# A change to a kernel

A Trainium2 kernel in Tile for eight cores. Each change is traced through the code before it is run; then its result is given, and at the end why.

## The inputs

From the reference program:

~~~python
kernel_name = 'mk_vit_tower_d1_tok_img768_r4_71fe2c'
~~~

The reference program's inputs, by name, type and shape, before any split over the cores:

~~~text
x: bfloat16 [16, 3, 128, 128]
L0_tok_patch_w: bfloat16 [192, 3, 16, 16]
L0_tok_patch_b: bfloat16 [192]
L0_tok_ln_g: bfloat16 [192]
L0_tok_ln_b: bfloat16 [192]
L0_tok_qkv_w: bfloat16 [192, 576]
L0_tok_qkv_b: bfloat16 [576]
L0_tok_proj_w: bfloat16 [192, 192]
L0_tok_proj_b: bfloat16 [192]
L0_tok_ff1_w: bfloat16 [192, 768]
L0_tok_ff1_b: bfloat16 [768]
L0_tok_ff2_w: bfloat16 [768, 192]
L0_tok_ff2_b: bfloat16 [192]
L0_attn_w_in: bfloat16 [576, 192]
L0_attn_w_out: bfloat16 [192, 192]
L0_ffn_w_fc: bfloat16 [768, 192]
L0_ffn_b_fc: bfloat16 [768]
L0_ffn_w_proj: bfloat16 [192, 768]
L0_ffn_b_proj: bfloat16 [192]
L0_ffn_alpha_e: bfloat16 [3]
L0_ffn_alpha_r: bfloat16 [3]
~~~

## The kernel

This version passes the check below.

~~~python
import numpy as np
from concourse import mybir
import concourse.bass as bass
F32 = mybir.dt.float32
BF = mybir.dt.bfloat16
F16 = mybir.dt.float16
I16 = mybir.dt.int16
ALU = mybir.AluOpType
ACT = mybir.ActivationFunctionType
AX = mybir.AxisListType
ET = mybir.EngineType
MAGIC = 12582912.0
O16 = 1536.0
D = 192
FF = 768
NLE = "natural_log_exp_and_others"
def input_shard_spec():
    return {"x": (("core_a", "core_b", "hbm"), None, None, None)}
def _tables():
    c = np.zeros((128, D + 6), np.float32)
    pos = np.arange(64, dtype=np.float32)[:, None]
    i = np.arange(D // 2, dtype=np.float32)[None, :]
    ang = pos / np.power(np.float32(10000.0), 2.0 * i / D)
    pe = np.zeros((64, D), np.float32)
    pe[:, 0::2] = np.sin(ang)
    pe[:, 1::2] = np.cos(ang)
    c[:64, :D] = pe
    c[64:, :D] = pe
    par = (np.arange(128) // 16) % 2
    o = D
    for q in range(2):
        m = (par == q).astype(np.float32)
        c[:, o + q] = m
        c[:, o + 2 + q] = -O16 * m
    c[:, o + 4] = 1e-5
    b = np.zeros((128, 32 + FF), np.float32)
    b[:64, 0:16] = 1.0
    b[64:, 16:32] = 1.0
    for j in range(3):
        for t in range(2):
            for p in range(2):
                u = 2 * j + t
                b[4 * j + 2 * t + p, 32 + u * 128 + p * 64 : 32 + u * 128 + p * 64 + 64] = -1.0
    m = np.zeros((128, D + FF), np.float32)
    h = np.arange(FF)
    e = np.arange(D)
    for base in (0, 32):
        for a, E in enumerate((96, 144, 192)):
            for k, R in enumerate((2, 3, 4)):
                r = base + a * 3 + k
                m[r, :D] = e < E
                m[r, D:] = h < R * E
    return c, b, m
def kernel(tc, ins, outs):
    nc = tc.nc
    with tc.manual_schedule(engines={ET.PE, ET.Activation, ET.DVE, ET.Pool}):
        _body(tc, nc, ins, outs[0])
def _body(tc, nc, ins, out):
    V, S, P, T, SY = nc.vector, nc.scalar, nc.gpsimd, nc.tensor, nc.sync
    cn, bn, mn = _tables()
    bfnp = mybir.dt.np(BF)
    ctab = nc.inline_tensor(cn, name="ctab")
    btab = nc.inline_tensor(bn.astype(bfnp), name="btab")
    mtab = nc.inline_tensor(mn.astype(bfnp), name="mtab")
    with (
        tc.sbuf_pool(name="w", bufs=1) as wp,
        tc.sbuf_pool(name="act", bufs=1) as ap,
        tc.psum_pool(name="psS", bufs=3) as psS,
        tc.psum_pool(name="psH", bufs=2) as psH,
        tc.psum_pool(name="psD", bufs=1) as psD,
        tc.psum_pool(name="psA", bufs=2) as psA,
    ):
        def sb(shape, dt, name):
            return ap.tile(list(shape), dt, name=name)
        def wt(shape, dt, name):
            return wp.tile(list(shape), dt, name=name)
        def pa(shape, dt=F32):
            return psA.tile(list(shape), dt, name="pa", tag="pa")
        def ph(shape=(128, 512), dt=F32):
            return psH.tile(list(shape), dt, name="hp", tag="hp")
        def pq():
            return [psS.tile([128, 512], F32, name="sp", tag="sp") for _ in range(3)]
        def ph2():
            ts = [ph(), ph()]
            return ts, (lambda u: ts[u // 3][:, (u % 3) * 128 : (u % 3) * 128 + 128])
        def flat(t_):
            return t_.rearrange("p a b -> p (a b)")
        def mm(o_, l, r, first, last=True):
            T.matmul(o_, lhsT=l, rhs=r, start=first, stop=last, skip_group_check=True)
        recvs = {}
        for k, n in (("c1", 2), ("cv", 2), ("c2", 3), ("c3", 1), ("c4", 2), ("c5", 2)):
            recvs[k] = sb([128, 32, n], F32, "recv_" + k)
        recv6 = sb([96, 8, 12], F32, "recv6")
        recv7 = sb([96, 8, 4], F32, "recv7")
        gath = sb([128, 2, 4, D], BF, "gath")
        X = wt([96, 8, 128], BF, "X")
        SY.dma_start(out=X[:], in_=ins["x"].rearrange("b c (g r) w -> (b c g) r w", r=8))
        idb = wt([128, 128], BF, "idb")
        pwn = [wt([96, FF], BF, f"pwn{t}") for t in range(2)]
        for t in range(2):
            (P if t else S).dma_start(out=pwn[t][:], in_=ins["L0_tok_patch_w"][t * 96 : t * 96 + 96].rearrange("p c h w -> p (c h w)"))
        S.preload_act_table_set(NLE)
        rows = wt([1, 2048], BF, "rows")
        P.dma_start(out=rows[0:1, 0:D], in_=ins["L0_tok_patch_b"][:].unsqueeze(0))
        P.memset(idb[:], 1.0)
        P.affine_select(idb[:], idb[:], [[-1, 128]], ALU.is_equal, 0.0, base=0, channel_multiplier=1)
        prm = wt([96, 96], BF, "prm")
        for b in range(2):
            P.tensor_copy(prm[:].rearrange("p (c u b h) -> p b c u h", c=3, u=2, b=2)[:, b],
                          idb[0:96, 48 * b : 48 * b + 48].rearrange("p (c h u) -> p c u h", c=3, u=2))
        off = {"patch_b": 0}
        pos = D
        def vec(pre, k):
            return ins["L0_" + pre + k][:].unsqueeze(0)
        def rowload(pre, k):
            nonlocal pos
            n = ins["L0_" + pre + k].shape[0]
            P.dma_start(out=rows[0:1, pos : pos + n], in_=vec(pre, k))
            off[k] = pos
            pos += n
        def row(k, a=0, n=None):
            return rows[0:1, off[k] + a : off[k] + a + n]
        def load(eng, src, shape, name, dt=BF):
            t_ = wt(shape, dt, name)
            eng.dma_start(out=t_[0 : src.shape[0]] if src.shape[0] != shape[0] else t_[:], in_=src)
            return t_
        def wsrc(key, pat, p):
            return ins[key].rearrange(pat, p=p)
        g_t = load(SY, ins["L0_tok_ln_g"][:].unsqueeze(0).to_broadcast([128, D]), [128, D], "g_t")
        lb_t = load(SY, ins["L0_tok_ln_b"][:].unsqueeze(0).to_broadcast([128, D]), [128, D], "lb_t")
        ct = load(SY, ctab[:], [128, cn.shape[1]], "ct", F32)
        ff1w = load(SY, wsrc("L0_tok_ff1_w", "(t p) f -> p t f", 96), [97, 2, FF], "ff1w")
        ff2w = load(SY, wsrc("L0_tok_ff2_w", "(t p) f -> p t f", 128), [128, 6, D], "ff2w")
        qkvw = load(SY, wsrc("L0_tok_qkv_w", "(t p) f -> p t f", 96), [97, 2, 3 * D], "qkvw")
        win = load(SY, wsrc("L0_attn_w_in", "(p t) f -> p t f", 96), [96, 6, D], "win")
        mt = load(SY, mtab[:], [128, mn.shape[1]], "mt")
        bt = load(SY, btab[:], [128, bn.shape[1]], "bt")
        wout = load(SY, wsrc("L0_attn_w_out", "(p t) f -> p t f", 96), [96, 2, D], "wout")
        projw = load(SY, wsrc("L0_tok_proj_w", "(t p) f -> p t f", 96), [97, 2, D], "projw")
        wfc = load(SY, wsrc("L0_ffn_w_fc", "(p t) f -> p t f", 128), [128, 6, D], "wfc")
        wpr = load(SY, wsrc("L0_ffn_w_proj", "(t p) f -> p t f", 96), [96, 2, FF], "wpr")
        P.dma_start(out=ff1w[96:97, 1, :], in_=vec("tok_", "ff1_b"))
        rowload("tok_", "ff2_b")
        P.dma_start(out=qkvw[96:97, 1, :], in_=vec("tok_", "qkv_b"))
        rowload("ffn_", "alpha_e")
        rowload("ffn_", "alpha_r")
        P.dma_start(out=projw[96:97, 1, :], in_=vec("tok_", "proj_b"))
        bfc = load(P, ins["L0_ffn_b_fc"].rearrange("(p t) -> p t", p=128), [128, 6], "bfc")
        rowload("ffn_", "b_proj")
        idf_t = wt([128, 128], F32, "idf")
        idf = idf_t[:]
        pe_t = ct[:, 0:D]
        o = D
        m01 = [ct[0:96, o + q : o + q + 1] for q in range(2)]
        mO = [ct[0:96, o + 2 + q : o + 3 + q] for q in range(2)]
        eps = ct[:, o + 4 : o + 5]
        oblk = bt[:, 0:32]
        dum = wt([128, 512], BF, "dum")
        V.memset(dum[:], 1.0)
        ones = wt([1, 128], BF, "ones")
        V.memset(ones[:], 1.0)
        vbd1 = sb([128, 2, D], BF, "vbd1")
        V.memset(vbd1[:], 0.0)
        vbd2 = sb([128, 2, D], BF, "vbd2")
        V.memset(vbd2[:], 0.0)
        cneg = wt([128, 128], F16, "cneg")
        V.memset(cneg[:], -O16)
        cneg_b = wt([128, 64], BF, "cneg_b")
        V.memset(cneg_b[:], -128.0)
        arow = wt([1, 128], F32, "arow")
        V.memset(arow[:], 0.0)
        one1 = wt([1, 1], F32, "one1")
        V.memset(one1[:], 1.0)
        ones64 = wt([128, 1], BF, "ones64")
        V.memset(ones64[:], 1.0)
        xt_tiles = {}
        for name in ("x0T", "yT", "c1T", "x1T", "zT", "z3T"):
            xt_tiles[name] = [sb([96, 128], BF, name + "0"), sb([97, 128], BF, name + "1")]
            if name != "zT":
                V.memset(xt_tiles[name][1][96:97, :], 1.0)
        nbig = wt([128, 1], F32, "nbig")
        V.memset(nbig[:], -1e30)
        mx = sb([128, 4], F32, "mx")
        V.memset(mx[:], 0.0)
        am4 = sb([128, 2], F32, "am4")
        V.memset(am4[:], 0.0)
        am5 = sb([128, 2], F32, "am5")
        V.memset(am5[:], 0.0)
        dps = psD.tile([128, 512], F32, name="dps")
        def warm(n, cols=512):
            for _ in range(n):
                T.matmul(dps[:, 0:cols], lhsT=dum[:, 0:128], rhs=dum[:, 0:cols], start=True, stop=True, skip_group_check=True)
        def copy_round(o_, src, scale, off_):
            S.activation(o_, src, ACT.Copy, bias=off_, scale=scale)
        def rstd_of(var, n, name):
            p = var.shape[0]
            ln_ = sb([p, n], F32, name + "_l")
            S.activation(ln_[:], var, ACT.Ln, bias=eps[0:p])
            rs = sb([p, n], F32, name + "_rs")
            S.activation(rs[:], ln_[:], ACT.Exp, scale=-0.5)
            return rs
        def ln_stats(src, name):
            st = sb([128, 6], F32, name + "_st")
            V.bn_stats(st[:], src)
            mv = sb([128, 2], F32, name + "_mv")
            V.bn_aggr(mv[:], st[:])
            return mv, rstd_of(mv[:, 1:2], 1, name)
        warm(3)
        pwT = [wt([128, 6, 96], BF, f"pwT{t}") for t in range(2)]
        XT = wt([128, 96, 8], BF, "XT")
        xp = pq()[0][:, 0:D]
        def pw_T(t, evac):
            tp = pa([128, 6, 96], BF)
            for k in range(6):
                T.transpose(tp[:, k, :], pwn[t][:, k * 128 : k * 128 + 128], idb[0:96, 0:96])
            evac(pwT[t][:], tp[:])
        Xw = X[:].rearrange("p r (w q) -> p w r q", q=16)
        Xp = []
        for i, (w0, nw, f) in enumerate(((0, 4, V.tensor_copy), (4, 2, S.copy), (6, 2, V.tensor_copy))):
            t_ = wt([96, nw, 8, 16], BF, f"Xp{i}")
            f(t_[:], Xw[:, w0 : w0 + nw])
            Xp += [t_[:, k].rearrange("p r q -> p (r q)") for k in range(nw)]
        for i in range(2):
            tp = ph([128, 4, 96])
            for w in range(4):
                mm(tp[:, w, :], Xp[4 * i + w], prm[:], w == 0)
            V.tensor_copy(XT[:, :, 4 * i : 4 * i + 4], tp[:].rearrange("p w n -> p n w"))
        pw_T(0, S.copy)
        pw_T(1, V.tensor_copy)
        mm(xp, ones[:], row("patch_b", 0, D), True, False)
        for t in range(2):
            for k in range(6):
                mm(xp[:, t * 96 : t * 96 + 96], XT[:, 16 * k : 16 * k + 16].rearrange("p n w -> p (n w)"), pwT[t][:, k, :], False, k == 5)
        bpe = wt([128, D], F32, "bpe")
        V.tensor_tensor(bpe[:], lb_t[:], pe_t, ALU.add)
        mv, rs = ln_stats(xp, "ln1")
        S.preload_act_table(ACT.Gelu_apprx_tanh)
        xg = sb([128, D], F32, "xg")
        V.scalar_tensor_tensor(xg[:], xp, mv[:, 0:1], g_t[:], ALU.subtract, ALU.mult)
        x0b = sb([128, D], BF, "x0b")
        V.scalar_tensor_tensor(x0b[:], xg[:], rs[:], bpe[:], ALU.mult, ALU.add)
        def evac2(src, name, split=True):
            o_ = xt_tiles[name]
            V.tensor_copy(o_[0][:], src[0][:])
            (S.copy if split else V.tensor_copy)(o_[1][0:96, :], src[1][:])
            return o_
        def transpose_bf(src, name, split=True):
            tp = [pa([96, 128], BF) for t in range(2)]
            for t in range(2):
                T.transpose(tp[t][:], src[:, t * 96 : t * 96 + 96], idb[:])
            return evac2(tp, name, split)
        def ff_hidden(xT, w1, name):
            ts, at = ph2()
            hT = sb([128, 6, 128], BF, name)
            for f in range(6):
                fs = slice(f * 128, f * 128 + 128)
                for kk in range(2):
                    mm(at(f), w1[0 : 96 + kk, kk, fs], xT[kk][:], f % 3 == 0 and kk == 0, kk == 1)
            for i in range(2):
                S.activation(flat(hT[:, 3 * i : 3 * i + 3, :]), ts[i][:, 0:384], ACT.Gelu_apprx_tanh)
            return hT
        V.tensor_copy(idf, idb[:])
        warm(4)
        x0T = transpose_bf(x0b, "x0T", False)
        warm(1)
        h0 = ff_hidden(x0T, ff1w, "h0")
        warm(1)
        S.preload_act_table_set(NLE)
        idh = wt([128, 128], F16, "idh")
        P.tensor_copy(idh[:], idb[:])
        cmx = ph
        def colmax(col, p, name):
            ps = cmx()[:, 0:128]
            T.transpose(ps[:, 0:p], col.to_broadcast([p, 128]), idf[0:p, 0:p])
            o_ = sb([128, 1], F32, name)
            jk = sb([128, p], F32, name + "_jk")
            V.tensor_scalar(jk[:], ps[:, 0:p], 1.0 / 127.0, 1e-8 / 127.0, ALU.mult, ALU.max, accum_out=o_[:])
            return o_
        ae = row("alpha_e", 0, 3).unsqueeze(2).to_broadcast([1, 3, 3])
        ar = row("alpha_r", 0, 3).unsqueeze(1).to_broadcast([1, 3, 3])
        wcol = [sb([96, 1], F32, f"wcol{i}") for i in range(2)]
        V.tensor_reduce(wcol[0][:], win[:], AX.XY, ALU.max, apply_absolute_value=True)
        for base in (0, 32):
            V.tensor_tensor(arow[:, base : base + 9].rearrange("p (a b) -> p a b", b=3), ae, ar, ALU.mult)
        yp = [pa([96, 128]) for t in range(2)]
        for t in range(2):
            mm(yp[t][:], row("ff2_b", t * 96, 96), ones[:], True, False)
        for f in range(6):
            if f == 3:
                swi = colmax(wcol[0][:], 96, "swi")
                iwi = sb([128, 1], F32, "iwi")
                V.reciprocal(iwi[:], swi[:])
                wq = sb([96, 6, D], F16, "wq")
                P.tensor_scalar(wq[:], win[:], iwi[0:96], O16, ALU.mult, ALU.add)
            for t in range(2):
                mm(yp[t][:], ff2w[:, f, t * 96 : t * 96 + 96], h0[:, f, :], False, f == 5)
        yT = evac2(yp, "yT", split=False)
        def headcols(w, t, par):
            return w[:, t, 2 * D : 3 * D].rearrange("p (h r d) -> p h r d", r=2, d=16)[:, :, par, :]
        def qkv_mms(xT, w, biased):
            qk = [ph([96, 2, 128]), ph([96, 2, 128])]
            vp = pa([128, 2, 96])
            kn = [96, 97 if biased else 96]
            for i in (1, 0):
                for t in range(2):
                    for kk in range(2):
                        mm(qk[i][:, t, :], w[0 : kn[kk], kk, i * D + t * 96 : i * D + t * 96 + 96], xT[kk][0 : kn[kk], :],
                           t == 0 and kk == 0, kk == 1)
            for par in range(2):
                for b in range(2):
                    for kk in range(2):
                        mm(vp[64 * par : 64 * par + 64, b, :], xT[kk][0 : kn[kk], b * 64 : b * 64 + 64],
                           headcols(w, kk, par)[0 : kn[kk]], b == 0 and kk == 0, kk == 1)
            return qk[0], qk[1], vp
        def scores(qT, kbd, more=None):
            sp = pq()
            for j in range(3):
                js = slice(32 * j, 32 * j + 32)
                for t in range(2):
                    for b in range(2):
                        T.matmul(sp[j][64 * b : 64 * b + 64, t * 128 : t * 128 + 128], lhsT=qT[js, t, b * 64 : b * 64 + 64],
                                 rhs=kbd[js, t, b].rearrange("p r k -> p (r k)"), start=t == 0, stop=True, skip_group_check=True)
                if more:
                    more(sp, j)
            return sp
        def av_j(cp, aT, vbd, j, first=True, last=True):
            for t in range(2):
                for b in range(2):
                    hp_ = 3 * t + j
                    T.matmul(cp[t][32 * j : 32 * j + 32, b * 64 : b * 64 + 64],
                             lhsT=vbd[:, b, hp_ * 32 : hp_ * 32 + 32],
                             rhs=aT(2 * j + t, b),
                             start=(first and b == 0), stop=last, skip_group_check=True)
        def av(cp, aT, vbd, first=True, last=True):
            for j in range(3):
                av_j(cp, aT, vbd, j, first, last)
        def vview(t_, par):
            return t_[64 * par : 64 * par + 64].rearrange("p b (h r d) -> p b h r d", r=2, d=16)[:, :, :, par, :]
        wqT = wt([96, 2, 3 * D], BF, "wqT")
        def wq_half(kk):
            tp = ph([96, 6, 96], F16)
            for t in range(6):
                T.transpose(tp[:, t, :], wq[:, t, kk * 96 : kk * 96 + 96], idh[0:96, 0:96])
            copy_round(wqT[:, kk, :].rearrange("p (e t) -> p t e", t=6), tp[:], 1.0, -O16)
        qp, kp, vp = qkv_mms(yT, qkvw, True)
        acp = pa([128, 1])
        mm(acp[:], arow[:], one1[:], True)
        kb1 = sb([96, 2, 2, 2, 64], BF, "kb1")
        kb1v = kb1[:].rearrange("p t b r k -> p (t b) r k")
        kv4 = kp[:].rearrange("p t (b k) -> p (t b) k", b=2)
        qT1 = sb([96, 2, 128], BF, "qT1")
        S.copy(qT1[:], qp[:])
        for par in range(2):
            V.tensor_scalar(kb1v[:, :, par, :], kv4, m01[par], None, ALU.mult)
        for par in range(2):
            S.copy(vview(vbd1, par), vp[64 * par : 64 * par + 64].rearrange("p b (h d) -> p b h d", d=16))
        wq_half(0)
        def transposed(sp, j):
            for t in range(2):
                for b in range(2):
                    js = slice(32 * j, 32 * j + 32)
                    c0 = 256 + t * 128 + b * 64
                    mm(sp[j][:, c0 : c0 + 64], kb1[js, t, b].rearrange("p r k -> p (r k)"), qT1[js, t, b * 64 : b * 64 + 64], False)
        sp1 = scores(qT1, kb1, transposed)
        nm1 = sb([128, 12], BF, "nm1")
        for j in range(3):
            V.tensor_reduce(nm1[:, 4 * j : 4 * j + 4], sp1[j][:, 0:256].rearrange("p (u k) -> p u k", k=64), AX.X, ALU.max)
        nmp = pa([12, 128], BF)
        T.transpose(nmp[:], nm1[:], idb[:])
        nmT = sb([12, 128], BF, "nmT")
        V.tensor_copy(nmT[:], nmp[:])
        acol = wt([128, 1], F32, "acol")
        V.tensor_copy(acol[:], acp[:])
        warm(1)
        for u in range(6):
            j, t = u // 2, u % 2
            mm(sp1[j][:, 256 + t * 128 : 384 + t * 128], bt[0:12, 32 + u * 128 : 160 + u * 128], nmT[:], False)
        flw = sb([128, 2], F32, "flw")
        V.tensor_scalar(flw[:], iwi[:].to_broadcast([128, 2]), 1e-8 / 127.0, None, ALU.mult)
        fk = sb([128, 1], F32, "fk")
        V.tensor_scalar(fk[:], iwi[:], iwi[:], 4e-8 / 127.0, ALU.mult, ALU.mult)
        sw2 = sb([128, 1], F32, "sw2")
        V.tensor_scalar(sw2[:], swi[:], swi[:], 0.25, ALU.mult, ALU.mult)
        flv = sb([128, 2], F32, "flv")
        V.memset(flv[:, 0:1], 1e-8 / 127.0)
        V.tensor_copy(flv[:, 1:2], flw[:, 0:1])
        aT1 = [sb([128, 2, 128], BF, f"aT1{i}") for i in range(3)]
        for i in range(3):
            S.activation(flat(aT1[i][:]), sp1[i][:, 256:512], ACT.Exp, scale=0.25)
        ahi = wt([128, 1], BF, "ahi")
        V.tensor_copy(ahi[:], acol[:])
        V.tensor_reduce(wcol[1][:], wout[:], AX.XY, ALU.max, apply_absolute_value=True)
        V.tensor_tensor(acol[32:64], acol[32:64], ahi[32:64], ALU.subtract)
        mo = wt([128, FF], BF, "mo")
        V.tensor_scalar(mo[:], mt[:, D:], acol[:], None, ALU.mult)
        dn1 = ph([96, 2, 128])
        cp1 = [pa([96, 128]) for t in range(2)]
        for j in range(3):
            for t in range(2):
                mm(dn1[32 * j : 32 * j + 32, t, :], oblk, aT1[j][:, t, :], t == 0)
            av_j(cp1, lambda u, b: aT1[u // 2][:, u % 2, b * 64 : b * 64 + 64], vbd1, j)
        rd1 = sb([96, 2, 128], F32, "rd1")
        S.activation(rd1[:], dn1[:], ACT.Ln)
        S.activation(rd1[:], rd1[:], ACT.Exp, scale=-1.0)
        S.preload_act_table(ACT.Gelu_apprx_tanh)
        x0 = sb([128, D], F32, "x0")
        V.scalar_tensor_tensor(x0[:], xg[:], rs[:], bpe[:], ALU.mult, ALU.add)
        w0m = wt([128, 6, D + 1], BF, "w0m")
        w1m = wt([96, 2, FF], BF, "w1m")
        mo6 = mo[:].rearrange("k (p t) -> k t p", t=6)
        def w0_mask(ps, g):
            for i in range(2):
                mm(ps[:, i * D : i * D + D], mo6[:, 2 * g + i, :], mt[:, 0:D], i == 0, True)
                mm(ps[:, 384 + i : 385 + i], mo6[:, 2 * g + i, :], ones64[:], False, True)
        def w0_mul(ps, g):
            gs = slice(2 * g, 2 * g + 2)
            V.tensor_tensor(w0m[:, gs, 0:D], wfc[:, gs, :], ps[:, 0:384].rearrange("p (a b) -> p a b", a=2), ALU.mult)
            V.tensor_tensor(w0m[:, gs, D], bfc[:, gs], ps[:, 384:386], ALU.mult)
        def w1_mask(ps, t, hh):
            mm(ps[0:96, 0:384], mt[:, t * 96 : t * 96 + 96], mo[:, hh * 384 : hh * 384 + 384], True)
        def w1_mul(ps, t, hh):
            hs = slice(hh * 384, hh * 384 + 384)
            V.tensor_tensor(w1m[:, t, hs], wpr[:, t, hs], ps[0:96, 0:384], ALU.mult)
        def w1_ev(ps, t, hh):
            hs = slice(hh * 384, hh * 384 + 384)
            msk = wt([96, 384], F32, f"msk{t}{hh}")
            S.copy(msk[:], ps[0:96, 0:384])
            P.tensor_tensor(w1m[:, t, hs], wpr[:, t, hs], msk[:], ALU.mult)
        w0T = wt([97, 2, FF], BF, "w0T")
        def w0_T(tp, t):
            n = 96 + t
            for f in range(6):
                T.transpose(tp[0:n, f, :], w0m[:, f, t * 96 : t * 96 + n], idb[:])
            S.copy(w0T[0:n, t, :].rearrange("p (e t) -> p t e", t=6), tp[0:n])
        w1T = wt([128, 6, D], BF, "w1T")
        def w1_T(tp, g):
            for f3 in range(3):
                f = g * 3 + f3
                for t in range(2):
                    T.transpose(tp[:, f3, t * 96 : t * 96 + 96], w1m[:, t, f * 128 : f * 128 + 128], idb[0:96, 0:96])
            S.copy(w1T[:, g * 3 : g * 3 + 3, :], tp[:])
        ps3 = pq()
        for g in range(3):
            w0_mask(ps3[g], g)
        c1T = xt_tiles["c1T"]
        for t in range(2):
            V.tensor_tensor(c1T[t][0:96, :], cp1[t][:], rd1[:, t, :], ALU.mult)
        xt_ = [pa([96, 128]) for t in range(2)]
        for t in range(2):
            mm(xt_[t][:], idb[0:96, 0:96], x0T[t][0:96, :], True, False)
            for kk in range(2):
                mm(xt_[t][:], projw[0 : 96 + kk, kk, t * 96 : t * 96 + 96], c1T[kk][:], False, kk == 1)
        x1T = evac2(xt_, "x1T", split=False)
        warm(1)
        h1 = ff_hidden(x1T, ff1w, "h1")
        S.preload_act_table_set(NLE)
        x1p = pa([128, D])
        for kk in range(2):
            mm(x1p[:], c1T[kk][:], projw[0 : 96 + kk, kk, :], kk == 0, kk == 1)
        x1 = sb([128, D], F32, "x1")
        V.tensor_tensor(x1[:], x1p[:], x0[:], ALU.add)
        for g in range(3):
            w0_mul(ps3[g], g)
        x2p = pa([128, D])
        mm(x2p[:], ones[:], row("ff2_b", 0, D), True, False)
        for f in range(6):
            mm(x2p[:], h1[:, f, :], ff2w[:, f, :], False, f == 5)
        wq_half(1)
        x2 = sb([128, D], F32, "x2")
        V.tensor_tensor(x2[:], x2p[:], x1[:], ALU.add)
        b1s = wt([1, D], BF, "b1s")
        bufs = [r[:] for r in recvs.values()] + [recv6[:], recv7[:], gath[:]]
        with tc.collective(replica_groups=[list(range(8))], shared_outs=bufs, sems=10) as cc:
            sems = list(cc.sems)
            def quad(cols, dst):
                n = dst.shape[1]
                V.tensor_reduce(dst, cols.unsqueeze(2).to_broadcast([128, n, 32]), AX.X, ALU.max, apply_transpose=True)
            def send(q, key):
                rv, n = recvs[key], q.shape[1]
                sem = sems.pop(0)
                src = q[0::32].unsqueeze(1).to_broadcast([4, 128, n])
                inc = cc.remote_dma_broadcast_einops(rv[:].rearrange("p (r a) n -> p r a n", a=4), src,
                                                     remote_sem=sem, repeat="R a p n -> S p R a n")
                g_ = sb([128, n if key in ("c1", "cv") else 1], F32, key + "_g")
                waited = []
                def recv(floor, cols=(0,)):
                    if not waited:
                        cc.wait_inc(sem, inc, acquire=[rv[:]])
                    waited.append(1)
                    for i in cols:
                        src = rv[:, :, i] if key in ("c1", "cv") else rv[:].rearrange("p x n -> p (x n)")
                        jk = sb([128, src.shape[1]], F32, f"{key}_jk{i}")
                        V.tensor_scalar(jk[:], src, 1.0 / 127.0, floor[:, i : i + 1], ALU.mult, ALU.max, accum_out=g_[:, i : i + 1])
                    return g_
                return recv
            def inv(g_, key):
                iv = sb([128, g_.shape[1]], F32, key + "_iv")
                V.reciprocal(iv[:], g_[:])
                return g_, iv
            def i16(t_):
                v = t_.bitcast(I16)
                if len(v.shape) == 2:
                    return v.rearrange("p (d z) -> p d z", z=2)[:, :, 0]
                return v.rearrange("p n (d z) -> p n d z", z=2)[:, :, :, 0]
            mv2, rs2 = ln_stats(x2[:], "ln2")
            swo = colmax(wcol[1][:], 96, "swo")
            iwo = sb([128, 1], F32, "iwo")
            V.reciprocal(iwo[:], swo[:])
            ps3 = pq()
            for t in range(2):
                w1_mask(ps3[t], t, 0)
            w1_mul(ps3[0], 0, 0)
            warm(3)
            zb = sb([128, D], BF, "zb")
            V.tensor_scalar(zb[:], x2[:], mv2[:, 0:1], rs2[:], ALU.subtract, ALU.mult)
            zT = transpose_bf(zb, "zT")
            z = sb([128, D], F32, "z")
            V.tensor_scalar(z[:], x2[:], mv2[:, 0:1], rs2[:], ALU.subtract, ALU.mult)
            qp, kp, vp = qkv_mms(zT, wqT, False)
            V.tensor_reduce(mx[0:96, 1:2], kp[:], AX.XY, ALU.max, apply_absolute_value=True)
            V.tensor_reduce(mx[0:96, 0:1], qp[:], AX.XY, ALU.max, apply_absolute_value=True)
            q1 = sb([128, 2], F32, "q1")
            quad(mx[:, 0:2], q1[:])
            rcv = send(q1[:], "c1")
            w1_ev(ps3[1], 1, 0)
            V.tensor_reduce(mx[:, 3:4], vp[:], AX.XY, ALU.max, apply_absolute_value=True)
            V.tensor_reduce(mx[:, 2:3], z[:], AX.X, ALU.max, apply_absolute_value=True)
            qv = sb([128, 2], F32, "qv")
            quad(mx[:, 2:4], qv[:])
            rcvv = send(qv[:], "cv")
            wo = sb([96, 2, D], F16, "wo")
            copy_round(wo[:], wout[:], iwo[0:96], O16)
            woT = wt([96, 2, D], F16, "woT")
            tp = pa([96, 2, 2, 96], F16)
            for kk in range(2):
                for t in range(2):
                    T.transpose(tp[:, kk, t, :], wo[:, t, kk * 96 : kk * 96 + 96], idh[0:96, 0:96])
            g1 = rcv(flw, (0, 1))
            i1 = sb([128, 2], F32, "i1")
            V.reciprocal(i1[:], g1[:])
            tq = sb([96, 2, 128], F16, "tq")
            copy_round(tq[:], qp[:], i1[0:96, 0:1], O16)
            tk = sb([96, 2, 128], F16, "tk")
            V.tensor_scalar(tk[:], kp[:], i1[0:96, 1:2], O16, ALU.mult, ALU.add)
            qb2 = sb([96, 2, 128], BF, "qb2")
            copy_round(qb2[:], tq[:], 1.0, -O16)
            gv = rcvv(flv, (1,))
            kb2 = sb([96, 2, 2, 2, 64], BF, "kb2")
            kb2v = kb2[:].rearrange("p t b r k -> p (t b) r k")
            tkv = tk[:].rearrange("p t (b k) -> p (t b) k", b=2)
            for par in range(2):
                V.tensor_scalar(kb2v[:, :, par, :], tkv, -O16, m01[par], ALU.add, ALU.mult)
            sp2 = scores(qb2, kb2)
            iv1 = sb([128, 2], F32, "iv1")
            V.reciprocal(iv1[:, 1:2], gv[:, 1:2])
            sqk = sb([128, 1], F32, "sqk")
            V.tensor_scalar(sqk[:], g1[:, 0:1], g1[:, 1:2], sw2[:], ALU.mult, ALU.mult)
            fl2 = sb([128, 1], F32, "fl2")
            V.tensor_scalar(fl2[:], i1[:, 0:1], i1[:, 1:2], fk[:], ALU.mult, ALU.mult)
            tv = sb([128, 2, 96], F16, "tv")
            copy_round(tv[:], vp[:], iv1[:, 1:2], O16)
            for par in range(2):
                copy_round(vview(vbd2, par), tv[64 * par : 64 * par + 64].rearrange("p b (h d) -> p b h d", d=16), 1.0, -O16)
            copy_round(woT[:].rearrange("p k (e t) -> p k t e", t=2), tp[:], 1.0, -O16)
            am = sb([128, 3], F32, "am")
            for j in range(3):
                V.tensor_reduce(am[:, j : j + 1], sp2[j][:, 0:256], AX.X, ALU.max, apply_absolute_value=True)
            q2 = sb([128, 3], F32, "q2")
            quad(am[:], q2[:])
            rcv = send(q2[:], "c2")
            nm2 = sb([128, 12], F32, "nm2")
            for j in range(3):
                V.tensor_reduce(nm2[:, 4 * j : 4 * j + 4], sp2[j][:, 0:256].rearrange("p (u k) -> p u k", k=64), AX.X, ALU.max, negate=True)
            w0_T(ph([97, 6, 128], BF), 0)
            warm(3)
            w0_T(ph([97, 6, 128], BF), 1)
            warm(4)
            g2, i2 = inv(rcv(fl2), "c2")
            cm = sb([128, 12], F32, "cm")
            V.tensor_scalar(cm[:], nm2[:], i2[:], MAGIC, ALU.mult, ALU.add)
            se = sb([128, 1], F32, "se")
            t2 = sb([128, 12, 64], F32, "t2")
            e2 = sb([128, 12, 64], F32, "e2")
            s2 = sb([128, 12], F32, "s2")
            for j in range(3):
                js = slice(4 * j, 4 * j + 4)
                V.scalar_tensor_tensor(t2[:, js, :], sp2[j][:, 0:256].rearrange("p (u k) -> p u k", k=64), i2[:],
                                       cm[:, js].unsqueeze(2).to_broadcast([128, 4, 64]), ALU.mult, ALU.add)
                if j == 0:
                    V.tensor_tensor(se[:], g2[:], sqk[:], ALU.mult)
                S.activation(e2[:, js, :], i16(t2[:, js, :]), ACT.Exp, scale=se[:])
            for j in range(3):
                js = slice(4 * j, 4 * j + 4)
                V.reduce_sum(s2[:, js], e2[:, js, :], axis=AX.X)
            am3 = sb([128, 1], F32, "am3")
            V.tensor_reduce(am3[:], s2[:], AX.X, ALU.min, negate=True)
            q3 = sb([128, 1], F32, "q3")
            quad(am3[:], q3[:])
            rcv = send(q3[:], "c3")
            r2 = sb([128, 12], F32, "r2")
            V.reciprocal(r2[:], s2[:])
            p2 = [sb([128, 4, 64], F16, f"p2{j}") for j in range(3)]
            warm(4)
            ps3 = pq()
            for t in range(2):
                w1_mask(ps3[t], t, 1)
            mm(ps3[2][0:1, 0:D], mo[:, 0:1], mt[:, 0:D], True)
            cp2 = [pa([96, 128]) for t in range(2)]
            av(cp2, lambda u, b: cneg_b[:, 0:64], vbd2, True, False)
            pTs = [ph([128, 512], F16), ph([128, 512], F16)]
            pT = lambda u: pTs[u // 3][:, (u % 3) * 128 : (u % 3) * 128 + 128]
            for j in (2, 0, 1):
                js = slice(4 * j, 4 * j + 4)
                (P if j == 2 else V).tensor_tensor(p2[j][:], e2[:, js, :], r2[:, js].unsqueeze(2).to_broadcast([128, 4, 64]), ALU.mult)
            for j in range(3):
                for t in range(2):
                    T.transpose(pT(2 * j + t), flat(p2[j][:, 2 * t : 2 * t + 2, :]), idh[:])
            warm(1)
            g3 = rcv(nbig)
            i3 = sb([128, 1], F32, "i3")
            V.tensor_scalar_mul(i3[:], g3[:], -127.0 * 127.0)
            aT2 = [sb([128, 3, 128], BF, f"aT2{i}") for i in range(2)]
            copy_round(flat(aT2[0][:]), pTs[0][:, 0:384], i3[:], 128.0)
            V.tensor_scalar(flat(aT2[1][:]), pTs[1][:, 0:384], i3[:], 128.0, ALU.mult, ALU.add)
            av(cp2, lambda u, b: aT2[u // 3][:, u % 3, b * 64 : b * 64 + 64], vbd2, False, True)
            for t in range(2):
                V.tensor_reduce(am4[0:96, t : t + 1], cp2[t][:], AX.X, ALU.max, apply_absolute_value=True)
            q4 = sb([128, 2], F32, "q4")
            quad(am4[:], q4[:])
            rcv = send(q4[:], "c4")
            rcvv(flv, (0,))
            V.reciprocal(iv1[:, 0:1], gv[:, 0:1])
            s4v = sb([128, 1], F32, "s4v")
            V.tensor_tensor(s4v[:], gv[:, 1:2], swi[:], ALU.mult)
            fv = sb([128, 1], F32, "fv")
            V.tensor_tensor(fv[:], iv1[:, 1:2], flw[:, 0:1], ALU.mult)
            sa = sb([128, 1], F32, "sa")
            V.reciprocal(sa[:], i3[:])
            sav = sb([128, 1], F32, "sav")
            V.tensor_tensor(sav[:], sa[:], s4v[:], ALU.mult)
            fl4 = sb([128, 1], F32, "fl4")
            V.tensor_tensor(fl4[:], fv[:], i3[:], ALU.mult)
            yq = [ph([96, 128]) for t in range(2)]
            for t in range(2):
                for kk in range(2):
                    mm(yq[t][:], woT[:, kk, t * 96 : t * 96 + 96], cneg[0:96, :], kk == 0, False)
            warm(3)
            zh = sb([128, D], F16, "zh")
            V.tensor_scalar(zh[:], z[:], iv1[:, 0:1], O16, ALU.mult, ALU.add)
            g4, i4 = inv(rcv(fl4), "c4")
            cq = [sb([96, 128], F16, f"cq{t}") for t in range(2)]
            V.tensor_scalar(cq[0][:], cp2[0][:], i4[0:96], O16, ALU.mult, ALU.add)
            copy_round(cq[1][:], cp2[1][:], i4[0:96], O16)
            for kk in range(2):
                for t in range(2):
                    mm(yq[t][:], woT[:, kk, t * 96 : t * 96 + 96], cq[kk][:], False, kk == 1)
            scw = sb([128, 1], F32, "scw")
            V.scalar_tensor_tensor(scw[:], g4[:], sav[:], swo[:], ALU.mult, ALU.mult)
            fl5 = sb([128, 1], F32, "fl5")
            V.tensor_scalar(fl5[:], i4[:], fl4[:], iwo[:], ALU.mult, ALU.mult)
            for t in range(2):
                V.tensor_reduce(am5[0:96, t : t + 1], yq[t][:], AX.X, ALU.max, apply_absolute_value=True)
            q5 = sb([128, 2], F32, "q5")
            quad(am5[:], q5[:])
            rcv = send(q5[:], "c5")
            zs = sb([96, 2, 128], F32, "zs")
            ztp = pa([96, 2, 128], F16)
            for t in range(2):
                T.transpose(ztp[:, t, :], zh[:, t * 96 : t * 96 + 96], idh[:])
            w1_T(pa([128, 3, D], BF), 0)
            warm(4)
            V.tensor_scalar(zs[:], ztp[:], -O16, gv[0:96, 0:1], ALU.add, ALU.mult)
            w1_mul(ps3[0], 0, 1)
            g5, i5 = inv(rcv(fl5), "c5")
            ty = [sb([96, 128], F32, f"ty{t}") for t in range(2)]
            sy = sb([128, 1], F32, "sy")
            V.tensor_tensor(sy[:], g5[:], scw[:], ALU.mult)
            V.tensor_scalar(ty[0][:], yq[0][:], i5[0:96], MAGIC, ALU.mult, ALU.add)
            copy_round(ty[1][:], yq[1][:], i5[0:96], MAGIC)
            r = sb([96, 2, 128], F32, "r")
            st6 = sb([96, 2, 6], F32, "st6")
            st7 = sb([96, 2, 2], F32, "st7")
            for t in range(2):
                V.scalar_tensor_tensor(r[:, t], i16(ty[t][:]), sy[0:96], zs[:, t], ALU.mult, ALU.add)
            for t in range(2):
                V.bn_stats(st6[:, t, :], r[:, t, :])
            sem6, sem7 = sems.pop(0), sems.pop(0)
            inc6 = cc.remote_dma_broadcast_einops(recv6[:], st6[:].rearrange("p t s -> p (t s)"), remote_sem=sem6, repeat="R p f -> S p R f")
            V.tensor_reduce(st7[:, :, 0], r[:], AX.X, ALU.max)
            V.tensor_reduce(st7[:, :, 1], r[:], AX.X, ALU.min, negate=True)
            inc7 = cc.remote_dma_broadcast_einops(recv7[:], st7[:].rearrange("p t s -> p (t s)"), remote_sem=sem7, repeat="R p f -> S p R f")
            w1_ev(ps3[1], 1, 1)
            warm(4)
            cc.wait_inc(sem6, inc6, acquire=[recv6[:]])
            rv6 = recv6[:].rearrange("p r (t s) -> p r t s", s=6)
            mv6 = sb([96, 2, 2], F32, "mv6")
            for t in range(2):
                V.bn_aggr(mv6[:, t, :], rv6[:, :, t, :])
            rs6 = rstd_of(mv6[:, :, 1], 2, "rs6")
            cc.wait_inc(sem7, inc7, acquire=[recv7[:]])
            ext = sb([96, 2, 2], F32, "ext")
            V.tensor_reduce(ext[:], recv7[:].rearrange("p r (t s) -> p t s r", s=2), AX.X, ALU.max)
            dv = sb([96, 2, 2], F32, "dv")
            V.tensor_tensor(dv[:, :, 0], ext[:, :, 0], mv6[:, :, 0], ALU.subtract)
            V.tensor_tensor(dv[:, :, 1], ext[:, :, 1], mv6[:, :, 0], ALU.add)
            dd = sb([96, 2], F32, "dd")
            V.tensor_reduce(dd[:], dv[:], AX.X, ALU.max)
            dm = sb([96, 2], F32, "dm")
            V.tensor_tensor(dm[:], dd[:], rs6[:], ALU.mult)
            dx = sb([96, 1], F32, "dx")
            V.tensor_reduce(dx[:], dm[:], AX.X, ALU.max)
            rn = [sb([96, 128], F32, f"rn{t}") for t in range(2)]
            for t in range(2):
                (P if t else V).tensor_scalar(rn[t][:], r[:, t], mv6[:, t, 0:1], rs6[:, t : t + 1], ALU.subtract, ALU.mult)
            s6 = colmax(dx[:], 96, "s6")
            i6 = sb([128, 1], F32, "i6")
            V.reciprocal(i6[:], s6[:])
            q6 = sb([96, 2, 128], F16, "q6")
            for t in range(2):
                V.tensor_scalar(q6[:, t], rn[t][:], i6[0:96], O16, ALU.mult, ALU.add)
            so6 = sb([128, 1], F32, "so6")
            S.mul(so6[:], s6[:], -O16)
            x2o = sb([128, D], F32, "x2o")
            S.activation(x2o[:], x2[:], ACT.Identity, bias=so6[:])
            warm(2)
            qtp = pa([128, D], F16)
            for t in range(2):
                T.transpose(qtp[:, t * 96 : t * 96 + 96], q6[:, t, :], idh[0:96, 0:96])
            x3 = sb([128, D], F32, "x3")
            V.scalar_tensor_tensor(x3[:], qtp[:], s6[:], x2o[:], ALU.mult, ALU.add)
            w1_T(pa([128, 3, D], BF), 1)
            mv3, rs3 = ln_stats(x3[:], "ln3")
            S.preload_act_table(ACT.Gelu_apprx_tanh)
            z3 = sb([128, D], BF, "z3")
            V.tensor_tensor(b1s[:], ps3[2][0:1, 0:D], row("b_proj", 0, D), ALU.mult)
            V.tensor_scalar(z3[:], x3[:], mv3[:, 0:1], rs3[:], ALU.subtract, ALU.mult)
            warm(4)
            z3T = transpose_bf(z3, "z3T", False)
            warm(1)
            h3 = ff_hidden(z3T, w0T, "h3")
            op = pa([128, D])
            mm(op[:], ones[:], b1s[:], True, False)
            for f in range(6):
                mm(op[:], h3[:, f, :], w1T[:, f, :], False, f == 5)
            ob = sb([128, D], BF, "ob")
            V.tensor_tensor(ob[:], op[:], x3[:], ALU.add)
            ov = out.rearrange("b s d -> (b s) d").rearrange("(r b i j) d -> r i b (j d)", r=8, b=2, j=4)
            for b in range(2):
                sem = sems.pop(0)
                inc = cc.remote_dma_broadcast_einops(gath[:, b], ob[64 * b : 64 * b + 64, :], remote_sem=sem,
                                                     repeat="R (i j) f -> S (R i) j f", sizes={"j": 4})
                cc.wait_inc(sem, inc, acquire=[gath[:, b]])
                (SY if b else S).dma_start(out=ov[:, :, b], in_=gath[:, b].rearrange("p j d -> p (j d)"))
~~~

## The check

Each version is built for the chip and then run in the instruction-level simulator with its race detector on. The run must end, and the outputs must be finite and agree with the reference within bounds. A version can fail by a data race, a semaphore race, a deadlock, NaN or inf, wrong values, a read of memory that it has not written, or a refusal by the build. The simulator fills memory that was never written with NaN and refuses most reads of bytes that still belong to an earlier tile. Tile gives a tile its slot at its first write; tiles of one tag take their slots in the order in which the code first writes them, while other ready work may be reordered; a deadlock over slots is found when the kernel is built. The race detector takes semaphore waits and drains, with what follows from them, as order. Queue order serves between TensorE's matmuls and transposes, except in the row-tile case below; on another engine it does not order a compute instruction's write after an earlier compute instruction's read, whatever the distance. It also counts as data races, when nothing orders them, two engines on one PSUM bank and 32-partition quadrant, reads included; two matmuls from different row tiles of one tiling mode into one bank and quadrant; and two Pool instructions in which different Q7 cores both read or both write the same 16 partitions, the cores being counted from each operand's start partition. A wait on an engine's compute instruction covers its earlier compute instructions. Most reads of SBUF or PSUM bytes last written under another tensor's name are refused, padding included.

## Change 1, to the kernel above

~~~diff
--- before.py
+++ after.py
@@ -92,7 +92,7 @@
             recvs[k] = sb([128, 32, n], F32, "recv_" + k)
         recv6 = sb([96, 8, 12], F32, "recv6")
         recv7 = sb([96, 8, 4], F32, "recv7")
-        gath = sb([128, 2, 4, D], BF, "gath")
+        gath = [sb([128, 4, D], BF, f"gath{b}") for b in range(2)]
         X = wt([96, 8, 128], BF, "X")
         SY.dma_start(out=X[:], in_=ins["x"].rearrange("b c (g r) w -> (b c g) r w", r=8))
         idb = wt([128, 128], BF, "idb")
@@ -312,16 +312,14 @@
                         mm(vp[64 * par : 64 * par + 64, b, :], xT[kk][0 : kn[kk], b * 64 : b * 64 + 64],
                            headcols(w, kk, par)[0 : kn[kk]], b == 0 and kk == 0, kk == 1)
             return qk[0], qk[1], vp
-        def scores(qT, kbd, more=None):
+        def scores(qT, kbd):
             sp = pq()
-            for j in range(3):
-                js = slice(32 * j, 32 * j + 32)
-                for t in range(2):
-                    for b in range(2):
+            for t in range(2):
+                for b in range(2):
+                    for j in range(3):
+                        js = slice(32 * j, 32 * j + 32)
                         T.matmul(sp[j][64 * b : 64 * b + 64, t * 128 : t * 128 + 128], lhsT=qT[js, t, b * 64 : b * 64 + 64],
                                  rhs=kbd[js, t, b].rearrange("p r k -> p (r k)"), start=t == 0, stop=True, skip_group_check=True)
-                if more:
-                    more(sp, j)
             return sp
         def av_j(cp, aT, vbd, j, first=True, last=True):
             for t in range(2):
@@ -361,12 +359,15 @@
                     js = slice(32 * j, 32 * j + 32)
                     c0 = 256 + t * 128 + b * 64
                     mm(sp[j][:, c0 : c0 + 64], kb1[js, t, b].rearrange("p r k -> p (r k)"), qT1[js, t, b * 64 : b * 64 + 64], False)
-        sp1 = scores(qT1, kb1, transposed)
+        sp1 = scores(qT1, kb1)
         nm1 = sb([128, 12], BF, "nm1")
         for j in range(3):
             V.tensor_reduce(nm1[:, 4 * j : 4 * j + 4], sp1[j][:, 0:256].rearrange("p (u k) -> p u k", k=64), AX.X, ALU.max)
+        transposed(sp1, 0)
+        transposed(sp1, 1)
         nmp = pa([12, 128], BF)
         T.transpose(nmp[:], nm1[:], idb[:])
+        transposed(sp1, 2)
         nmT = sb([12, 128], BF, "nmT")
         V.tensor_copy(nmT[:], nmp[:])
         acol = wt([128, 1], F32, "acol")
@@ -459,7 +460,7 @@
             mm(x1p[:], c1T[kk][:], projw[0 : 96 + kk, kk, :], kk == 0, kk == 1)
         x1 = sb([128, D], F32, "x1")
         V.tensor_tensor(x1[:], x1p[:], x0[:], ALU.add)
-        for g in range(3):
+        for g in range(2):
             w0_mul(ps3[g], g)
         x2p = pa([128, D])
         mm(x2p[:], ones[:], row("ff2_b", 0, D), True, False)
@@ -469,7 +470,7 @@
         x2 = sb([128, D], F32, "x2")
         V.tensor_tensor(x2[:], x2p[:], x1[:], ALU.add)
         b1s = wt([1, D], BF, "b1s")
-        bufs = [r[:] for r in recvs.values()] + [recv6[:], recv7[:], gath[:]]
+        bufs = [r[:] for r in recvs.values()] + [recv6[:], recv7[:], gath[0][:], gath[1][:]]
         with tc.collective(replica_groups=[list(range(8))], shared_outs=bufs, sems=10) as cc:
             sems = list(cc.sems)
             def quad(cols, dst):
@@ -503,13 +504,13 @@
                     return v.rearrange("p (d z) -> p d z", z=2)[:, :, 0]
                 return v.rearrange("p n (d z) -> p n d z", z=2)[:, :, :, 0]
             mv2, rs2 = ln_stats(x2[:], "ln2")
+            w0_mul(ps3[2], 2)
             swo = colmax(wcol[1][:], 96, "swo")
             iwo = sb([128, 1], F32, "iwo")
             V.reciprocal(iwo[:], swo[:])
             ps3 = pq()
             for t in range(2):
                 w1_mask(ps3[t], t, 0)
-            w1_mul(ps3[0], 0, 0)
             warm(3)
             zb = sb([128, D], BF, "zb")
             V.tensor_scalar(zb[:], x2[:], mv2[:, 0:1], rs2[:], ALU.subtract, ALU.mult)
@@ -522,6 +523,7 @@
             q1 = sb([128, 2], F32, "q1")
             quad(mx[:, 0:2], q1[:])
             rcv = send(q1[:], "c1")
+            w1_ev(ps3[0], 0, 0)
             w1_ev(ps3[1], 1, 0)
             V.tensor_reduce(mx[:, 3:4], vp[:], AX.XY, ALU.max, apply_absolute_value=True)
             V.tensor_reduce(mx[:, 2:3], z[:], AX.X, ALU.max, apply_absolute_value=True)
@@ -645,8 +647,6 @@
                 for kk in range(2):
                     mm(yq[t][:], woT[:, kk, t * 96 : t * 96 + 96], cneg[0:96, :], kk == 0, False)
             warm(3)
-            zh = sb([128, D], F16, "zh")
-            V.tensor_scalar(zh[:], z[:], iv1[:, 0:1], O16, ALU.mult, ALU.add)
             g4, i4 = inv(rcv(fl4), "c4")
             cq = [sb([96, 128], F16, f"cq{t}") for t in range(2)]
             V.tensor_scalar(cq[0][:], cp2[0][:], i4[0:96], O16, ALU.mult, ALU.add)
@@ -658,6 +658,8 @@
             V.scalar_tensor_tensor(scw[:], g4[:], sav[:], swo[:], ALU.mult, ALU.mult)
             fl5 = sb([128, 1], F32, "fl5")
             V.tensor_scalar(fl5[:], i4[:], fl4[:], iwo[:], ALU.mult, ALU.mult)
+            zh = sb([128, D], F16, "zh")
+            V.tensor_scalar(zh[:], z[:], iv1[:, 0:1], O16, ALU.mult, ALU.add)
             for t in range(2):
                 V.tensor_reduce(am5[0:96, t : t + 1], yq[t][:], AX.X, ALU.max, apply_absolute_value=True)
             q5 = sb([128, 2], F32, "q5")
@@ -697,27 +699,27 @@
             for t in range(2):
                 V.bn_aggr(mv6[:, t, :], rv6[:, :, t, :])
             rs6 = rstd_of(mv6[:, :, 1], 2, "rs6")
+            smn = sb([96, 2, 2], F32, "smn")
+            V.tensor_scalar(smn[:, :, 0], mv6[:, :, 0], -1.0, None, ALU.mult)
+            V.tensor_copy(smn[:, :, 1], mv6[:, :, 0])
             cc.wait_inc(sem7, inc7, acquire=[recv7[:]])
             ext = sb([96, 2, 2], F32, "ext")
             V.tensor_reduce(ext[:], recv7[:].rearrange("p r (t s) -> p t s r", s=2), AX.X, ALU.max)
             dv = sb([96, 2, 2], F32, "dv")
-            V.tensor_tensor(dv[:, :, 0], ext[:, :, 0], mv6[:, :, 0], ALU.subtract)
-            V.tensor_tensor(dv[:, :, 1], ext[:, :, 1], mv6[:, :, 0], ALU.add)
-            dd = sb([96, 2], F32, "dd")
-            V.tensor_reduce(dd[:], dv[:], AX.X, ALU.max)
-            dm = sb([96, 2], F32, "dm")
-            V.tensor_tensor(dm[:], dd[:], rs6[:], ALU.mult)
+            V.tensor_tensor(dv[:], ext[:], smn[:], ALU.add)
+            dm = sb([96, 2, 2], F32, "dm")
+            V.tensor_tensor(dm[:], dv[:], rs6[:].unsqueeze(2).to_broadcast([96, 2, 2]), ALU.mult)
             dx = sb([96, 1], F32, "dx")
-            V.tensor_reduce(dx[:], dm[:], AX.X, ALU.max)
+            V.tensor_reduce(dx[:], dm[:], AX.XY, ALU.max)
             rn = [sb([96, 128], F32, f"rn{t}") for t in range(2)]
             for t in range(2):
                 (P if t else V).tensor_scalar(rn[t][:], r[:, t], mv6[:, t, 0:1], rs6[:, t : t + 1], ALU.subtract, ALU.mult)
             s6 = colmax(dx[:], 96, "s6")
             i6 = sb([128, 1], F32, "i6")
             V.reciprocal(i6[:], s6[:])
-            q6 = sb([96, 2, 128], F16, "q6")
-            for t in range(2):
-                V.tensor_scalar(q6[:, t], rn[t][:], i6[0:96], O16, ALU.mult, ALU.add)
+            q6 = [sb([96, 128], F16, f"q6{t}") for t in range(2)]
+            V.tensor_scalar(q6[0][:], rn[0][:], i6[0:96], O16, ALU.mult, ALU.add)
+            copy_round(q6[1][:], rn[1][:], i6[0:96], O16)
             so6 = sb([128, 1], F32, "so6")
             S.mul(so6[:], s6[:], -O16)
             x2o = sb([128, D], F32, "x2o")
@@ -725,7 +727,7 @@
             warm(2)
             qtp = pa([128, D], F16)
             for t in range(2):
-                T.transpose(qtp[:, t * 96 : t * 96 + 96], q6[:, t, :], idh[0:96, 0:96])
+                T.transpose(qtp[:, t * 96 : t * 96 + 96], q6[t][:], idh[0:96, 0:96])
             x3 = sb([128, D], F32, "x3")
             V.scalar_tensor_tensor(x3[:], qtp[:], s6[:], x2o[:], ALU.mult, ALU.add)
             w1_T(pa([128, 3, D], BF), 1)
@@ -747,7 +749,7 @@
             ov = out.rearrange("b s d -> (b s) d").rearrange("(r b i j) d -> r i b (j d)", r=8, b=2, j=4)
             for b in range(2):
                 sem = sems.pop(0)
-                inc = cc.remote_dma_broadcast_einops(gath[:, b], ob[64 * b : 64 * b + 64, :], remote_sem=sem,
+                inc = cc.remote_dma_broadcast_einops(gath[b][:], ob[64 * b : 64 * b + 64, :], remote_sem=sem,
                                                      repeat="R (i j) f -> S (R i) j f", sizes={"j": 4})
-                cc.wait_inc(sem, inc, acquire=[gath[:, b]])
-                (SY if b else S).dma_start(out=ov[:, :, b], in_=gath[:, b].rearrange("p j d -> p (j d)"))
+                cc.wait_inc(sem, inc, acquire=[gath[b][:]])
+                (SY if b else S).dma_start(out=ov[:, :, b], in_=gath[b][:].rearrange("p j d -> p (j d)"))
~~~

### Trace

1. Hunks in order.
 - `gath` becomes two tiles `[128, 4, D]` BF.
 - `scores` loses `more` and its loop order becomes t, b, j (tag `sp`).
 - `transposed` is called after the `nm1` reductions: j = 0 and 1 before the `nmp` transpose, j = 2 after it.
 - `w0_mul(ps3[2], 2)` moves behind `ln_stats(x2[:], "ln2")`.
 - `bufs` lists both `gath` tiles.
 - `w1_mul(ps3[0], 0, 0)` becomes `w1_ev(ps3[0], 0, 0)` after the `c1` send (new tile `msk00`).
 - `zh` is computed later.
 - `smn` is new, `dm` is reshaped, and `dv` and `dx` are computed differently.
 - `q6` splits into two tiles, the second written by ScalarE.
 - The final gathers use `gath[b]`.

2. `gath`. The destination was `gath[:, b]`, shape [128, 4, 192]; now it is `gath[b][:]`, the same shape. The pattern `"R (i j) f -> S (R i) j f"` with j = 4 gives i = 16 and R·i = 128, as before. Both tiles stand in `bufs`. Each `wait_inc` acquires the tile that the following `dma_start` reads, and the sem pops are unchanged in number: c1, cv, c2, c3, c4, c5, sem6, sem7 and two at the end make ten, against `sems=10`.

3. `scores` slots. At t = 0, b = 0 the first writes go to `sp[0]`, `sp[1]`, `sp[2]`, the same first-write order as before. Three `sp` slots exist, and an unwritten tile takes none: `xp` used one, so `sp1` takes the other two and then that one, which is free after `xg`. The rotation holds.

4. `scores` flags. For j = 0: (t0, b0) starts and clears quadrants 0 and 1 of bank `sp[0]`; (t0, b1) clears quadrants 2 and 3; (t1, b0) and (t1, b1) have start False and write columns 128-255, whose bits are clear, so they overwrite. j = 2 is alike in its own bank. The new interleave puts row tiles 0, 32 and 64 side by side on the queue. Could they meet in one bank? Row tile j writes only `sp[j]`, so no.

5. `transposed` for j = 0 and 1. It writes columns 256-511 without `first_mm`. The Trainium skill's PSUM page says a clear bit means overwrite, and each bank had all four quadrants cleared at t = 0. No engine wrote those columns since, so the values match the earlier version. VectorE reads `sp1[j][:, 0:256]` of the same bank just before; does PE wait? Tile serializes a same-bank pair on two engines within a tensor, so the write follows the reduction.

6. The subtle place is `transposed(sp1, 2)`, issued after `T.transpose(nmp[:], nm1[:], idb[:])`. It uses `js` = 64:96, row tile 64, and writes all partitions of bank `sp1[2]`. Later, u = 4 and 5 run `mm(sp1[2][:, ...], bt[0:12, ...], nmT[:], False)`, with K = 12 at partition 0: row tile 0, same bank, same columns, accumulating. Are the two ordered?

7. By semaphore: the `nmT` matmul waits on `V.tensor_copy(nmT[:], nmp[:])`, which waits on the `nmp` transpose. That covers j = 0 and 1, which precede the transpose, but not j = 2. So u = 2 and 3 against j = 1 are closed by this wait, and u = 4 and 5 against j = 2 are not. Before the change all three were covered.

8. By queue: between them stands `warm(1)`, a matmul with `dum[:, 0:128]`, K = 128 over all four row groups, into `dps`. PE is under `manual_schedule`, so the position holds. This matmul shares rows 64-95 with `transposed(sp1, 2)` and rows 0-31 with the `nmT` matmuls, and it is in another tiling mode. Queue order holds on each link (row tile 64 to full array, full array to row tile 0), so the chain orders the pair. The Trainium skill's TensorE page also says matmuls start and complete in program order. The remaining risk is a detector that compares the pair directly and ignores the full-array step. The printed rule does not require that reading.

9. `w0_mul(ps3[2], 2)` still runs before `ps3 = pq()` rebinds the name, so it reads the w0 mask. The new `ps3[0]` and `ps3[1]` take the slots of the old first two, whose `w0_mul` calls come earlier. `w0m[:, 4:6]` is written well before `w0_T`.

10. `w1_ev(ps3[0], 0, 0)`. ScalarE copies PSUM to `msk00` in SBUF, then Pool multiplies SBUF operands, so Pool never touches PSUM. The name `msk00` is distinct from `msk10` and `msk11`; it adds 1536 bytes per partition, small growth. `sp2` needs that PSUM slot back: the S copy sits ahead of anything on ScalarE that needs `sp2`, and depends only on `w1_mask`, issued earlier. No cycle. `w1_T(..., 0)` reads `w1m[:, t, 0:384]`, both halves written by Pool with a tracked dependency.

11. `zh` needs `z` and `iv1[:, 0:1]`, both earlier. Its reader is the `ztp` transpose after the `c5` send, still later.

12. Extrema. `ext[..., 0]` is the maximum and `ext[..., 1]` is minus the minimum. `smn` holds −mean and +mean in that order, both halves written. `dv` therefore equals the earlier two results. `rs6[:].unsqueeze(2)` broadcasts to [96, 2, 2]. Since `rs6` is positive, multiplying before the maximum gives the same `dx` under `AX.XY`.

13. `q6[1]` uses `copy_round` with the `i6[0:96]` scale and bias O16, writing F16 to SBUF, the form already used for `cq[1]`. `rn[1]` from Pool is tracked. The transposes read `q6[t][:]`, [96, 128], against `idh[0:96, 0:96]`: legal shapes.

14. Weighing. Bits, slots, names and values agree. The riskiest access is `transposed(sp1, 2)` against the `nmT` matmuls into `sp1[2]`: no semaphore orders them, and `warm(1)` between them closes it through queue order. A pass is forecast, with a data race on that bank as the main alternative.

Verdict before the run: it passes the check (chance of passing: 69 in 100).

### Result

The version failed with a data race.

~~~text
concourse.bass_interp.WorkerRaceCondition: Worker process crashed during simulation: 1 (exit code 1), 2 (exit code 1), 3 (exit code 1), 4 (exit code 1), 5 (exit code 1), 6 (exit code 1), 7 (exit code 1), 8 (exit code 1)
Worker 1 raised bass_rust.PsumBankConflict: PSUM bank conflict (core 0): PE WRITE(sp_394) and the earlier PE WRITE(sp_394) both use PSUM bank 0, partitions 0-31, and nothing orders them: the earlier instruction is PE instruction #236 and engine PE is only synchronized with PE instructions through #228. PSUM collision: two Tensor Engine matmuls from different row tiles (stationary operands at SBUF partitions 64 and 0, tiling mode 32x128) write the same PSUM bank quadrant (partitions 0-127 and 0-127) without ordering. The PE array runs different row tiles of one tiling mode concurrently; on trn2 [cut]
Prior Instruction I-424 :  PE Matmult out=[dt.float32@sp_394_set+448:[[512, 128], [1, 64]]] in=[dt.bfloat16@qT1_378_set+16576:[[256, 32], [1, 64]], dt.bfloat16@kb1_377_set+33152:[[512, 32], [1, 128]]] start_tensor_calc=False stop_tensor_calc=True tile_size=(32, 128) tile_position=(64, 0) ldweights=False  layer=timed_kernel
Current Instruction I-434 :  PE Matmult out=[dt.float32@sp_394_set+256:[[512, 128], [1, 128]]] in=[dt.bfloat16@nmT_425_set:[[128, 12], [1, 128]], dt.bfloat16@bt_155_set+544:[[800, 12], [1, 128]]] start_tensor_calc=False stop_tensor_calc=True tile_size=(32, 128) tile_position=(0, 0) ldweights=False  layer=timed_kernel
Prior Instruction Traceback:
File "kernel.py", line 57, in kernel
_body(tc, nc, ins, outs[0])
File "kernel.py", line 370, in _body
transposed(sp1, 2)
File "kernel.py", line 361, in transposed
mm(sp[j][:, c0 : c0 + 64], kb1[js, t, b].rearrange("p r k -> p (r k)"), qT1[js, t, b * 64 : b * 64 + 64], False)
~~~

## Trying a fix

Step 7 named this pair. I-424 (PE #236, offset 448, row tile 64) is the last write of `transposed(sp1, 2)`; I-434 (offset 256, row tile 0) is u = 4. Likely #228, where PE's synchronization ends, is the `nmp` transpose, so the call must precede that transpose.

~~~diff
--- before.py
+++ after.py
@@ -366,7 +366,7 @@
         transposed(sp1, 0)
         transposed(sp1, 1)
+        transposed(sp1, 2)
         nmp = pa([12, 128], BF)
         T.transpose(nmp[:], nm1[:], idb[:])
-        transposed(sp1, 2)
         nmT = sb([12, 128], BF, "nmT")
         V.tensor_copy(nmT[:], nmp[:])
~~~

The wait for `nmT` reaches PE through the `nmp` transpose, which now follows all twelve transposed score matmuls, so it orders row tiles 32 and 64 before the row tile 0 writes. No slot, byte count or first-write order changes, and both the calls and the transpose already wait for VectorE's reductions. The remaining risk is a second fault in the later hunks that this stop hid, such as `w1_ev` or the split `gath`. Chance of passing: 90 in 100.

The patched version passed the check.

The run confirms that `transposed(sp1, 2)` ahead of the `nmp` transpose passes the check, with the change's other hunks in place, none of them tested alone; the patched version was not run on a chip. The patch cures the fault. It takes back only the change's placement of the j = 2 matmuls behind the transpose. Any place between `scores` and the transpose would also give that order. That #228 is the transpose was the try's guess, marked likely.

## Why change 1 failed

The deciding rule is in the check's text and the message: queue order does not serve between different row tiles of one tiling mode on one bank and quadrant. The Trainium skill's PSUM page also leaves that synchronization to software. Before the change, `more(sp, j)` inside `scores` issued these matmuls ahead of the transpose.

Whether a full-array matmul between them keeps this pair apart on a chip is not settled and not run.

The trace in hindsight. Step 8 went wrong. Steps 6 and 7 had named the exact pair and shown that no semaphore covers it. Step 8 then said "the chain orders the pair" through `warm(1)`. It assumed that two queue-order links, each through a full-array matmul, add up to an order between row tiles 64 and 0. The check grants queue order between TensorE instructions "except in the row-tile case below", with no exemption for an instruction in between.

Step 8 also leaned on the skill's statement that matmuls start and complete in program order, without the PSUM page's warning that different row tiles may not access one bank at once.

The remaining counts recheck: ten semaphores, 1536 bytes for `msk00`, the same `sp` order, with `sp1[2]` back in the slot that `xp` used. Step 14's weighing repeats step 8's error.

To carry over. When a matmul moves past the instruction whose semaphore wait covered it, check every later matmul from another row tile of the same tiling mode into the same PSUM bank and quadrant, even on other columns. For this detector a full-array matmul queued between the two is no order.
